# Second convolution run twice, with activations spilled as bytes, in place of the float32 spill of its output

A Trainium2 kernel in raw Bass, reviewed for correctness before it was run.

## The reference

~~~python
import numpy as np
import jax
import jax.numpy as jnp
def _softmax(x, axis=-1):
    return jax.nn.softmax(x, axis=axis)
def _gelu(x):
    return jax.nn.gelu(x, approximate=True)
def _silu(x):
    return jax.nn.silu(x)
def _sigmoid(x):
    return jax.nn.sigmoid(x)
def _layernorm(x, axis=-1, eps=1e-5):
    m = jnp.mean(x, axis=axis, keepdims=True)
    v = jnp.var(x, axis=axis, keepdims=True)
    return (x - m) / jnp.sqrt(v + eps)
def _scatter_add(tgt, idx, src, axis=0):
    return tgt.at[idx].add(src)
def _segment_sum(src, seg, n):
    return jax.ops.segment_sum(src, seg, n)
kernel_name = 'mk_conv_seq_d1_conv_nchw128_f72050'
def setup_inputs(seed: int = 0):
    np.random.seed(seed)
    _w = jnp.asarray
    def _rec_inputs():
        import jax
        import jax.numpy as jnp
        _gk = jax.random.key(seed)
        x = -0.0003957 + 1 * jax.random.normal(jax.random.fold_in(_gk, 1), (32, 128, 56, 56), jnp.float32)
        return x
    x = _rec_inputs()
    def _L0_conv_setup():
        import jax, jax.numpy as jnp
        import numpy as np
        WL_W = 8
        WL_A = 8
        EPS = 1e-05
        def _quant_ste(x, bits):
            n = float(2 ** (bits - 1) - 1)
            s = jnp.max(jnp.abs(x)) + 1e-12
            xq = jnp.round(x / s * n) / n * s
            return x + jax.lax.stop_gradient(xq - x)
        def _qconv(x, w):
            xq = _quant_ste(x, WL_A)
            wq = _quant_ste(w, WL_W)
            return jax.lax.conv_general_dilated(xq, wq, window_strides=(1, 1), padding=((1, 1), (1, 1)), dimension_numbers=('NCHW', 'OIHW', 'NCHW'))
        def _bn(x, gamma, beta):
            mean = jnp.mean(x, axis=(0, 2, 3), keepdims=True)
            var = jnp.var(x, axis=(0, 2, 3), keepdims=True)
            xn = (x - mean) * jax.lax.rsqrt(var + EPS)
            return xn * gamma[None, :, None, None] + beta[None, :, None, None]
        key = jax.random.key(seed)
        ks = jax.random.split(key, 3)
        B, C, H, W = (32, 128, 56, 56)
        return {'x': jax.random.normal(ks[0], (B, C, H, W), dtype=jnp.float32), 'w1': jax.random.normal(ks[1], (C, C, 3, 3), dtype=jnp.float32) * 0.05, 'gamma1': jnp.ones((C,), dtype=jnp.float32), 'beta1': jnp.zeros((C,), dtype=jnp.float32), 'w2': jax.random.normal(ks[2], (C, C, 3, 3), dtype=jnp.float32) * 0.05, 'gamma2': jnp.ones((C,), dtype=jnp.float32), 'beta2': jnp.zeros((C,), dtype=jnp.float32)}
    _L0_conv_all = _L0_conv_setup()
    _L0_conv_in = {k: v for k, v in _L0_conv_all.items() if k in ('w1', 'gamma1', 'beta1', 'w2', 'gamma2', 'beta2', )}
    del _L0_conv_all
    return {
        "x": x,
        "L0_conv_w1": _L0_conv_in["w1"],
        "L0_conv_gamma1": _L0_conv_in["gamma1"],
        "L0_conv_beta1": _L0_conv_in["beta1"],
        "L0_conv_w2": _L0_conv_in["w2"],
        "L0_conv_gamma2": _L0_conv_in["gamma2"],
        "L0_conv_beta2": _L0_conv_in["beta2"],
    }
def reference(x, L0_conv_w1, L0_conv_gamma1, L0_conv_beta1, L0_conv_w2, L0_conv_gamma2, L0_conv_beta2):
    import jax
    import jax.numpy as jnp
    def _L0_conv_ref(x, w1, gamma1, beta1, w2, gamma2, beta2):
        import jax, jax.numpy as jnp
        import numpy as np
        WL_W = 8
        WL_A = 8
        EPS = 1e-05
        def _quant_ste(x, bits):
            n = float(2 ** (bits - 1) - 1)
            s = jnp.max(jnp.abs(x)) + 1e-12
            xq = jnp.round(x / s * n) / n * s
            return x + jax.lax.stop_gradient(xq - x)
        def _qconv(x, w):
            xq = _quant_ste(x, WL_A)
            wq = _quant_ste(w, WL_W)
            return jax.lax.conv_general_dilated(xq, wq, window_strides=(1, 1), padding=((1, 1), (1, 1)), dimension_numbers=('NCHW', 'OIHW', 'NCHW'))
        def _bn(x, gamma, beta):
            mean = jnp.mean(x, axis=(0, 2, 3), keepdims=True)
            var = jnp.var(x, axis=(0, 2, 3), keepdims=True)
            xn = (x - mean) * jax.lax.rsqrt(var + EPS)
            return xn * gamma[None, :, None, None] + beta[None, :, None, None]
        identity = x
        out = _qconv(x, w1)
        out = _bn(out, gamma1, beta1)
        out = jax.nn.relu(out)
        out = _qconv(out, w2)
        out = _bn(out, gamma2, beta2)
        out = out + identity
        return jax.nn.relu(out)
    def _gn(v, G=32, eps=1e-5):
        B_, C_, H_, W_ = v.shape
        g = v.reshape(B_, G, C_ // G, H_, W_)
        m = jnp.mean(g, axis=(2, 3, 4), keepdims=True)
        s = jnp.var(g, axis=(2, 3, 4), keepdims=True)
        return ((g - m) / jnp.sqrt(s + eps)).reshape(v.shape)
    def _ln_c(v, eps=1e-6):
        m = jnp.mean(v, axis=1, keepdims=True)
        s = jnp.var(v, axis=1, keepdims=True)
        return (v - m) / jnp.sqrt(s + eps)
    def _ln_t(v, eps=1e-5):
        m = jnp.mean(v, axis=-1, keepdims=True)
        s = jnp.var(v, axis=-1, keepdims=True)
        return (v - m) / jnp.sqrt(s + eps)
    def _to_tokens(v):
        B_, C_, H_, W_ = v.shape
        return v.reshape(B_, C_, H_ * W_).transpose(0, 2, 1)
    def _from_tokens(t, like):
        B_, C_, H_, W_ = like.shape
        return t.transpose(0, 2, 1).reshape(B_, C_, H_, W_)
    x = _L0_conv_ref(x, L0_conv_w1, L0_conv_gamma1, L0_conv_beta1, L0_conv_w2, L0_conv_gamma2, L0_conv_beta2)
    return x
_drawn_inputs = setup_inputs
def setup_inputs(seed=0):
    import zlib
    import numpy as np
    out = dict(_drawn_inputs(seed))
    spreads = {'L0_conv_gamma1': (1.0, 0.2),
     'L0_conv_beta1': (0.0, 0.1),
     'L0_conv_gamma2': (1.0, 0.2),
     'L0_conv_beta2': (0.0, 0.1)}
    factors = {}
    for name, (base, spread) in spreads.items():
        noise = np.random.default_rng([zlib.crc32(name.encode()), seed]).standard_normal(out[name].shape)
        drawn = base * np.exp(spread * noise) if base else spread * noise
        out[name] = jnp.asarray(drawn.astype(out[name].dtype))
    for name, factor in factors.items():
        out[name] = (out[name] * factor).astype(out[name].dtype)
    return out
~~~

## The kernel before

This version passed the check below.

~~~python
from contextlib import ExitStack
import numpy as np
import concourse.bass as bass
from concourse import mybir
ALU = mybir.AluOpType
ACT = mybir.ActivationFunctionType
AX = mybir.AxisListType
F32 = mybir.dt.float32
BF16 = mybir.dt.bfloat16
RMAX = bass.bass_isa.ReduceOp.max
P = 128
LEVELS = 127.0
MAGIC = 12582912.0
TINY = 1e-12
EPS = 1e-5
G = 8
XS = 4
ROWS = 8
def conv_bn_block(nc, x, w1, gamma1, beta1, w2, gamma2, beta2, out):
    B, C, H, W = x.shape
    assert C == P and w1.shape == (P, P, 3, 3) and B % 8 == 0 and H % ROWS == 0
    HW = H * W
    CH = H // ROWS
    CN = ROWS * W
    NG = B // G
    TAPS = 9
    HP, WP = H + 2, W + 2
    BD, AD = 6, 2
    KEPT = NG - 1
    GA, GB, GC, GD = 0, KEPT, 2 * KEPT, 3 * KEPT
    x_d = x.rearrange("b c h w -> c b (h w)")
    w1_d, w2_d = (w.rearrange("o c h w -> o (c h w)") for w in (w1, w2))
    out_d = out.rearrange("b c h w -> c b (h w)")
    y1_d = nc.dram_tensor("y1_spill", (P, B, HW), F32, kind="Internal").ap()
    y2_d = nc.dram_tensor("y2_spill", (P, B, HW), F32, kind="Internal").ap()
    with ExitStack() as ctx:
        def sb(name, shape, dt):
            return ctx.enter_context(nc.sbuf_tensor(name, shape, dt))
        def sem(name):
            return ctx.enter_context(nc.semaphore(name))
        ring = sb("ring", [P, G, HW], F32)
        x_ring = sb("x_ring", [P, XS, HW], F32)
        quant = sb("quant", [P, 2, HP, WP], BF16)
        w_raw = sb("w_raw", [P, 2, P * TAPS], F32)
        w_q = sb("w_q", [P, 2, P * TAPS], BF16)
        w_t = sb("w_t", [P, 2, TAPS, P], BF16)
        ident = sb("ident", [P, P], BF16)
        stats = sb("stats", [P, G, CH, BD], F32)
        found = sb("found", [P, G, AD + 1], F32)
        moments = sb("moments", [P, B, AD + 1], F32)
        spread = sb("spread", [P, BD], F32)
        total = sb("total", [P, AD], F32)
        x_found = sb("x_found", [P, G], F32)
        x_max = sb("x_max", [P, B], F32)
        par = sb("par", [P, 4], F32)
        magic = sb("magic", [P, 1], F32)
        w_part = sb("w_part", [P, 2], F32)
        x_part = sb("x_part", [P, 1], F32)
        z_part = sb("z_part", [P, 1], F32)
        w_range = sb("w_range", [P, 2], F32)
        x_range = sb("x_range", [P, 1], F32)
        z_range = sb("z_range", [P, 1], F32)
        w_steps = sb("w_steps", [P, 2], F32)
        x_steps = sb("x_steps", [P, 1], F32)
        sink = sb("sink", [P, 1], F32)
        names = ("ge_zero", "sign1", "gamma1_abs", "within", "var", "unit", "var_eps", "root", "r", "rr", "scale1",
                 "shift1", "scale2", "shift2", "offset", "top", "z_steps", "z_scale", "z_bias")
        numbers = sb("numbers", [P, len(names)], F32)
        def v(name):
            k = names.index(name)
            return numbers[:, k:k + 1]
        bank = [ctx.enter_context(nc.psum_tensor(f"bank{c}", [P, 512], F32)) for c in range(CH)]
        loaded = [sem(f"loaded{j}") for j in range(G)]
        x_loaded = [sem(f"x_loaded{j}") for j in range(XS)]
        stored = [sem(f"stored{j}") for j in range(G)]
        w_loaded = sem("w_loaded")
        par_loaded = sem("par_loaded")
        ident_zero = sem("ident_zero")
        ident_ready = sem("ident_ready")
        const_ready = sem("const_ready")
        range_found = sem("range_found")
        part_max = sem("part_max")
        all_max = sem("all_max")
        w_rate = sem("w_rate")
        w_scaled = sem("w_scaled")
        w_rounded = sem("w_rounded")
        w_copied = sem("w_copied")
        rate_ready = sem("rate_ready")
        scaled = sem("scaled")
        q_ready = sem("q_ready")
        chunk_ready = sem("chunk_ready")
        evicted = sem("evicted")
        sum_done = sem("sum_done")
        relu_done = sem("relu_done")
        step = sem("step")
        var_ready = sem("var_ready")
        root = sem("root")
        aggregated = sem("aggregated")
        item_counted = sem("item_counted")
        kept = sem("kept")
        max_found = sem("max_found")
        block = ctx.enter_context(nc.Block())
        def first_image(group):
            return (group % NG) * G
        def load_target(group):
            return (group + 1) * 16
        @block.sync
        def _(sp):
            def load(src, group, j):
                sp.dma_start(ring[:, j:j + 1, :],
                             src[:, bass.ds(first_image(group) + j, 1), :]).then_inc(loaded[j], 16)
            for j in range(G):
                load(x_d, 0, j)
            with sp.Fori(1, NG) as i:
                for j in range(G):
                    sp.wait_ge(range_found, (i - 1) * G + j + 1)
                    load(x_d, i, j)
            def spill_and_load(n, first_group, dst, src):
                with sp.Fori(0, KEPT) as i:
                    for j in range(G):
                        item = n * B + i * G + j
                        sp.wait_ge(evicted, CH + (item + 1) * CH)
                        sp.dma_start(dst[:, bass.ds(first_image(first_group + i) + j, 1), :],
                                     ring[:, j:j + 1, :]).then_inc(stored[j], 16)
                        sp.wait_ge(item_counted, item + 1)
                        if n == 0:
                            sp.wait_ge(max_found, item + 1)
                        sp.wait_ge(stored[j], (n * KEPT + i + 1) * 16)
                        load(src, first_group + i + 1, j)
            spill_and_load(0, GB, y1_d, x_d)
            spill_and_load(1, GC, y2_d, y1_d)
            def identity(i, j, k):
                sp.dma_start(x_ring[:, k:k + 1, :],
                             x_d[:, bass.ds(first_image(GD + i) + j, 1), :]).then_inc(x_loaded[k], 16)
            def next_identity(i, j):
                sp.wait_ge(sum_done, i * G + j + 1)
                if j < G - XS:
                    identity(i, j + XS, j)
                else:
                    identity(i + 1, j + XS - G, j - (G - XS))
            for j in range(XS):
                identity(0, j, j)
            with sp.Fori(0, NG - 1) as i:
                for j in range(G):
                    next_identity(i, j)
                    sp.wait_ge(stored[j], (2 * KEPT + i + 1) * 16)
                    load(y2_d, GD + i + 1, j)
            for j in range(G - XS):
                next_identity(NG - 1, j)
            for j in range(G):
                sp.wait_ge(stored[j], (2 * KEPT + NG) * 16)
        @block.gpsimd
        def _(pool):
            nc.gpsimd.memset(ident[:], 0.0).then_inc(ident_zero, 1)
            pool.wait_ge(ident_zero, 1)
            nc.gpsimd.affine_select(out=ident[:], in_=ident[:], compare_op=ALU.not_equal, fill=1.0, base=0,
                                    pattern=[[-1, P]], channel_multiplier=1).then_inc(ident_ready, 1)
            pool.wait_ge(part_max, 1)
            nc.gpsimd.partition_all_reduce(w_range[:], w_part[:], P, RMAX).then_inc(all_max, 1)
            pool.wait_ge(part_max, 2)
            nc.gpsimd.partition_all_reduce(x_range[:], x_part[:], P, RMAX).then_inc(all_max, 1)
            pool.wait_ge(part_max, 3)
            nc.gpsimd.partition_all_reduce(z_range[:], z_part[:], P, RMAX).then_inc(all_max, 1)
        @block.tensor
        def _(pe):
            pe.wait_ge(ident_ready, 1)
            for n in range(2):
                pe.wait_ge(w_rounded, n + 1)
                taps = w_q[:, n, :].rearrange("p (c t) -> p t c", t=TAPS)
                for t in range(TAPS):
                    turned = bank[2 * n + t // 8][:].bitcast(BF16)
                    mm = pe.transpose(turned[:, (t % 8) * P:(t % 8 + 1) * P], taps[:, t, :], ident[:])
                mm.then_inc(chunk_ready, 1)
            def convolve(n):
                with pe.Fori(0, B // 2) as i:
                    for j in range(2):
                        item = n * B + i * 2 + j
                        pe.wait_ge(q_ready, item + 1)
                        for c in range(CH):
                            pe.wait_ge(evicted, item * CH + c + 1)
                            for t in range(TAPS):
                                ky, kx = t // 3, t % 3
                                mm = pe.matmul(bank[c][:, 0:CN], w_t[:, n, t, :],
                                               quant[:, j, c * ROWS + ky:c * ROWS + ky + ROWS, kx:kx + W],
                                               start=(t == 0), stop=(t == TAPS - 1))
                            mm.then_inc(chunk_ready, 1)
            pe.wait_ge(w_copied, 2)
            convolve(0)
            convolve(1)
        @block.scalar
        def _(act):
            act.dma_start(w_raw[:, 0, :], w1_d).then_inc(w_loaded, 16)
            act.dma_start(w_raw[:, 1, :], w2_d).then_inc(w_loaded, 16)
            for k, vec in enumerate((gamma1, beta1, gamma2, beta2)):
                act.dma_start(par[:, k:k + 1], vec.rearrange("(p o) -> p o", o=1)).then_inc(par_loaded, 16)
            act.wait_ge(w_rate, 1)
            for n in range(2):
                nc.scalar.activation(w_raw[:, n, :], w_raw[:, n, :], ACT.Identity, bias=magic[:],
                                     scale=w_steps[:, n:n + 1]).then_inc(w_scaled, 1)
            for n in range(2):
                act.wait_ge(chunk_ready, n + 1)
                nc.scalar.copy(w_t[:, n, 0:8, :], bank[2 * n][:].bitcast(BF16).rearrange("p (t o) -> p t o", o=P))
                last = nc.scalar.copy(w_t[:, n, 8, :], bank[2 * n + 1][:].bitcast(BF16)[:, 0:P])
                last.then_inc(w_copied, 1)
            act.wait_ge(w_copied, 2)
            nc.scalar.copy(sink[:], magic[:]).then_inc(evicted, CH)
            def scale_item(n, group, j):
                here = ring[:, j, :]
                act.wait_ge(loaded[j], load_target(group))
                if n == 0:
                    op = nc.scalar.activation(here, here, ACT.Identity, bias=magic[:], scale=x_steps[:])
                else:
                    op = nc.scalar.activation(here, here, ACT.Relu, bias=v("z_bias"), scale=v("z_scale"))
                op.then_inc(scaled, 1)
            def turn(n, first_group, i, last):
                for j in range(G):
                    if j + 1 < G:
                        scale_item(n, first_group + i, j + 1)
                    elif not last:
                        scale_item(n, first_group + i + 1, 0)
                    item = n * B + i * G + j
                    for c in range(CH):
                        act.wait_ge(chunk_ready, 2 + item * CH + c + 1)
                        nc.scalar.copy(ring[:, j, c * CN:(c + 1) * CN], bank[c][:, 0:CN]).then_inc(evicted, 1)
            for n, first_group in ((0, GB), (1, GC)):
                act.wait_ge(rate_ready, n + 1)
                scale_item(n, first_group, 0)
                with act.Fori(0, NG - 1) as i:
                    turn(n, first_group, i, False)
                turn(n, first_group, NG - 1, True)
                act.wait_ge(var_ready, n + 1)
                nc.scalar.activation(v("root"), v("var_eps"), ACT.Sqrt).then_inc(root, 1)
            act.wait_ge(rate_ready, 3)
            with act.Fori(0, NG) as i:
                for j in range(G):
                    here = ring[:, j:j + 1, :]
                    act.wait_ge(sum_done, i * G + j + 1)
                    nc.scalar.activation(here, here, ACT.Relu, bias=v("shift2")).then_inc(relu_done, 1)
                    act.wait_ge(relu_done, i * G + j + 1)
                    act.dma_start(out_d[:, bass.ds(first_image(GD + i) + j, 1), :], here).then_inc(stored[j], 16)
        @block.vector
        def _(dve):
            links = [0]
            def link(op):
                links[0] += 1
                op.then_inc(step, 1)
                dve.wait_ge(step, links[0])
            nc.vector.memset(magic[:], MAGIC)
            link(nc.vector.memset(quant[:], 0.0))
            dve.wait_ge(w_loaded, 32)
            nc.vector.tensor_reduce(w_part[:], w_raw[:], AX.X, ALU.max,
                                    apply_absolute_value=True).then_inc(part_max, 1)
            dve.wait_ge(par_loaded, 64)
            link(nc.vector.tensor_scalar(v("ge_zero"), par[:, 0:1], 0.0, None, ALU.is_ge))
            link(nc.vector.tensor_scalar(v("sign1"), v("ge_zero"), 2.0, -1.0, ALU.mult, ALU.add))
            link(nc.vector.tensor_tensor(v("gamma1_abs"), par[:, 0:1], v("sign1"), ALU.mult))
            dve.wait_ge(all_max, 1)
            link(nc.vector.tensor_scalar(w_range[:], w_range[:], TINY, None, ALU.add))
            link(nc.vector.reciprocal(w_steps[:], w_range[:]))
            nc.vector.tensor_scalar(w_steps[:], w_steps[:], LEVELS, None, ALU.mult).then_inc(w_rate, 1)
            def x_ranges(lo, hi):
                with dve.Fori(lo, hi) as i:
                    for j in range(G):
                        dve.wait_ge(loaded[j], load_target(i))
                        nc.vector.tensor_reduce(x_found[:, j:j + 1], ring[:, j, :], AX.X, ALU.max,
                                                apply_absolute_value=True).then_inc(range_found, 1)
                    dve.wait_ge(range_found, (i + 1) * G)
                    nc.vector.tensor_copy(x_max[:, bass.ds(i * G, G)], x_found[:]).then_inc(kept, 1)
                    dve.wait_ge(kept, i + 1)
            x_ranges(0, 1)
            dve.wait_ge(w_scaled, 1)
            nc.vector.tensor_scalar(w_q[:, 0, :], w_raw[:, 0, :], MAGIC, v("sign1"),
                                    ALU.subtract, ALU.mult).then_inc(w_rounded, 1)
            dve.wait_ge(w_scaled, 2)
            nc.vector.tensor_scalar(w_q[:, 1, :], w_raw[:, 1, :], MAGIC, None,
                                    ALU.subtract).then_inc(w_rounded, 1)
            x_ranges(1, NG)
            dve.wait_ge(kept, NG)
            nc.vector.tensor_reduce(x_part[:], x_max[:], AX.X, ALU.max).then_inc(part_max, 1)
            dve.wait_ge(all_max, 2)
            link(nc.vector.tensor_scalar(x_range[:], x_range[:], TINY, None, ALU.add))
            link(nc.vector.reciprocal(x_steps[:], x_range[:]))
            nc.vector.tensor_scalar(x_steps[:], x_steps[:], LEVELS, None, ALU.mult).then_inc(rate_ready, 1)
            def round_item(n, item, j, reuse=True):
                dve.wait_ge(scaled, item + 1)
                if reuse:
                    dve.wait_ge(chunk_ready, 2 + (item - 1) * CH)
                here = ring[:, j, :].rearrange("p (h w) -> p h w", w=W)
                inside = quant[:, j % 2, 1:H + 1, 1:W + 1]
                if n == 0:
                    op = nc.vector.tensor_scalar(inside, here, MAGIC, None, ALU.subtract)
                else:
                    op = nc.vector.tensor_scalar(inside, here, MAGIC, MAGIC, ALU.add, ALU.subtract)
                op.then_inc(q_ready, 1)
            def aggregate(j):
                nc.vector.bn_aggr(found[:, j, 0:AD],
                                  stats[:, j, :, :].rearrange("p c s -> p (c s)")).then_inc(aggregated, 1)
            def keep(n, i, lo, hi):
                nc.vector.tensor_copy(moments[:, bass.ds(i * G + lo, hi - lo), :],
                                      found[:, lo:hi, :]).then_inc(kept, 1)
            def turn(n, i, last):
                for j in range(G):
                    item = n * B + i * G + j
                    if j > 0:
                        dve.wait_ge(item_counted, item)
                    if j + 1 < G or not last:
                        round_item(n, item + 1, (j + 1) % G)
                    if j > 0:
                        aggregate(j - 1)
                    for c in range(CH):
                        dve.wait_ge(evicted, CH + item * CH + c + 1)
                        op = nc.vector.bn_stats(stats[:, j, c, :], ring[:, j, c * CN:(c + 1) * CN])
                    op.then_inc(item_counted, 1)
                    if n == 0:
                        nc.vector.tensor_reduce(found[:, j, AD:AD + 1], ring[:, j, :], AX.X,
                                                ALU.max).then_inc(max_found, 1)
                dve.wait_ge(item_counted, n * B + (i + 1) * G)
                if n == 0:
                    dve.wait_ge(max_found, (i + 1) * G)
                dve.wait_ge(aggregated, n * B + (i + 1) * G - 1)
                keep(n, i, 0, G - 1)
                aggregate(G - 1)
                dve.wait_ge(aggregated, n * B + (i + 1) * G)
                keep(n, i, G - 1, G)
                dve.wait_ge(kept, NG + 2 * (n * NG + i + 1))
            def batch_norm(n, gamma, beta, x_rng):
                dve.wait_ge(kept, NG + (n + 1) * 2 * NG)
                link(nc.vector.bn_stats(spread[:], moments[:, :, 0]))
                link(nc.vector.bn_aggr(total[:], spread[:]))
                link(nc.vector.tensor_reduce(v("within"), moments[:, :, 1], AX.X, ALU.add))
                link(nc.vector.scalar_tensor_tensor(v("var"), v("within"), 1.0 / B, total[:, 1:2], ALU.mult, ALU.add))
                link(nc.vector.tensor_scalar(v("unit"), x_rng, 1.0 / LEVELS, None, ALU.mult))
                link(nc.vector.tensor_scalar(v("unit"), v("unit"), w_range[:, n:n + 1], 1.0 / LEVELS,
                                             ALU.mult, ALU.mult))
                link(nc.vector.tensor_scalar(v("var_eps"), v("var"), v("unit"), v("unit"), ALU.mult, ALU.mult))
                op = nc.vector.tensor_scalar(v("var_eps"), v("var_eps"), EPS, None, ALU.add)
                op.then_inc(var_ready, 1)
                dve.wait_ge(root, n + 1)
                link(nc.vector.reciprocal(v("r"), v("root")))
                link(nc.vector.tensor_scalar(v("rr"), v("r"), v("r"), v("var_eps"), ALU.mult, ALU.mult))
                link(nc.vector.tensor_scalar(v("rr"), v("rr"), -0.5, 1.5, ALU.mult, ALU.add))
                link(nc.vector.tensor_scalar(v("r"), v("r"), v("rr"), v("unit"), ALU.mult, ALU.mult))
                link(nc.vector.tensor_tensor(v(f"scale{n + 1}"), v("r"), gamma, ALU.mult))
                link(nc.vector.tensor_tensor(v("offset"), total[:, 0:1], v(f"scale{n + 1}"), ALU.mult))
                link(nc.vector.tensor_tensor(v(f"shift{n + 1}"), beta, v("offset"), ALU.subtract))
            for n in range(2):
                dve.wait_ge(rate_ready, n + 1)
                round_item(n, n * B, 0, reuse=(n == 1))
                with dve.Fori(0, NG - 1) as i:
                    turn(n, i, False)
                turn(n, NG - 1, True)
                if n == 0:
                    batch_norm(0, v("gamma1_abs"), par[:, 1:2], x_range[:])
                    link(nc.vector.tensor_reduce(v("top"), moments[:, :, AD], AX.X, ALU.max))
                    link(nc.vector.tensor_scalar(v("top"), v("top"), v("scale1"), v("shift1"), ALU.mult, ALU.add))
                    nc.vector.tensor_scalar(z_part[:], v("top"), 0.0, None, ALU.max).then_inc(part_max, 1)
                    dve.wait_ge(all_max, 3)
                    link(nc.vector.tensor_scalar(z_range[:], z_range[:], TINY, None, ALU.add))
                    link(nc.vector.reciprocal(v("z_steps"), z_range[:]))
                    link(nc.vector.tensor_scalar(v("z_steps"), v("z_steps"), LEVELS, None, ALU.mult))
                    link(nc.vector.tensor_tensor(v("z_scale"), v("scale1"), v("z_steps"), ALU.mult))
                    nc.vector.tensor_tensor(v("z_bias"), v("shift1"), v("z_steps"), ALU.mult).then_inc(rate_ready, 1)
            batch_norm(1, par[:, 2:3], par[:, 3:4], z_range[:])
            nc.vector.tensor_copy(sink[:], v("shift2")).then_inc(rate_ready, 1)
            with dve.Fori(0, NG) as i:
                for j in range(G):
                    here = ring[:, j, :]
                    dve.wait_ge(loaded[j], load_target(GD + i))
                    dve.wait_ge(x_loaded[j % XS], (i * (G // XS) + j // XS + 1) * 16)
                    nc.vector.scalar_tensor_tensor(here, here, v("scale2"), x_ring[:, j % XS, :],
                                                   ALU.mult, ALU.add).then_inc(sum_done, 1)
def kernel(**inputs):
    import concourse.bacc as bacc
    from concourse.bass_utils import run_bass_kernel_spmd
    names = ["x", "L0_conv_w1", "L0_conv_gamma1", "L0_conv_beta1", "L0_conv_w2", "L0_conv_gamma2", "L0_conv_beta2"]
    nc = bacc.Bacc("TRN2", target_bir_lowering=False, num_devices=1)
    arrays, args = {}, []
    for name in names:
        a = np.ascontiguousarray(inputs[name])
        arrays[f"in_{name}"] = a
        args.append(nc.dram_tensor(f"in_{name}", a.shape, mybir.dt.from_np(a.dtype), kind="ExternalInput").ap())
    shape = arrays["in_x"].shape
    args.append(nc.dram_tensor("out_0", shape, F32, kind="ExternalOutput").ap())
    conv_bn_block(nc, *args)
    result = run_bass_kernel_spmd(nc, [arrays], core_ids=[0])
    return result.results[0]["out_0"]
~~~

## The change

The version drops the float32 spill of the second convolution's output. During the statistics pass it stores the quantized activations of the first 24 images as uint8 and takes batch statistics straight from PSUM, and it keeps the last eight outputs in `ring`. The final pass reloads the bytes and repeats those 24 convolutions. It adds the scaled result to the identity in `x_ring`, applies the ReLU, and interleaves the work with the eight kept images, so that TensorE work replaces DMA traffic.

~~~diff
--- before.py
+++ after.py
@@ -6,8 +6,9 @@
 ACT = mybir.ActivationFunctionType
 AX = mybir.AxisListType
 F32 = mybir.dt.float32
 BF16 = mybir.dt.bfloat16
+U8 = mybir.dt.uint8
 RMAX = bass.bass_isa.ReduceOp.max
 P = 128
 LEVELS = 127.0
 MAGIC = 12582912.0
@@ -26,22 +27,28 @@
     TAPS = 9
     HP, WP = H + 2, W + 2
     BD, AD = 6, 2
     KEPT = NG - 1
-    GA, GB, GC, GD = 0, KEPT, 2 * KEPT, 3 * KEPT
+    GA, GB, GC = 0, KEPT, 2 * KEPT
+    KEEPERS = tuple(range(0, G, G // (G // NG)))
+    AGAIN = tuple(j for j in range(G) if j not in KEEPERS)
+    NK, NA = len(KEEPERS), len(AGAIN)
+    assert NK * NG == G and NA * NG == KEPT * G and NA % 2 == 0
+    PARTS = ((0, (CH + 1) // 2), ((CH + 1) // 2, CH))
     x_d = x.rearrange("b c h w -> c b (h w)")
     w1_d, w2_d = (w.rearrange("o c h w -> o (c h w)") for w in (w1, w2))
     out_d = out.rearrange("b c h w -> c b (h w)")
     y1_d = nc.dram_tensor("y1_spill", (P, B, HW), F32, kind="Internal").ap()
-    y2_d = nc.dram_tensor("y2_spill", (P, B, HW), F32, kind="Internal").ap()
+    z8_d = nc.dram_tensor("z8_spill", (P, KEPT * G, HW), U8, kind="Internal").ap()
     with ExitStack() as ctx:
         def sb(name, shape, dt):
             return ctx.enter_context(nc.sbuf_tensor(name, shape, dt))
         def sem(name):
             return ctx.enter_context(nc.semaphore(name))
         ring = sb("ring", [P, G, HW], F32)
         x_ring = sb("x_ring", [P, XS, HW], F32)
         quant = sb("quant", [P, 2, HP, WP], BF16)
+        z8 = sb("z8", [P, 2, HW], U8)
         w_raw = sb("w_raw", [P, 2, P * TAPS], F32)
         w_q = sb("w_q", [P, 2, P * TAPS], BF16)
         w_t = sb("w_t", [P, 2, TAPS, P], BF16)
         ident = sb("ident", [P, P], BF16)
@@ -72,8 +79,10 @@
         bank = [ctx.enter_context(nc.psum_tensor(f"bank{c}", [P, 512], F32)) for c in range(CH)]
         loaded = [sem(f"loaded{j}") for j in range(G)]
         x_loaded = [sem(f"x_loaded{j}") for j in range(XS)]
         stored = [sem(f"stored{j}") for j in range(G)]
+        z8_stored = [sem(f"z8_stored{k}") for k in range(2)]
+        z8_loaded = [sem(f"z8_loaded{k}") for k in range(2)]
         w_loaded = sem("w_loaded")
         par_loaded = sem("par_loaded")
         ident_zero = sem("ident_zero")
         ident_ready = sem("ident_ready")
@@ -89,8 +98,9 @@
         scaled = sem("scaled")
         q_ready = sem("q_ready")
         chunk_ready = sem("chunk_ready")
         evicted = sem("evicted")
+        z8_ready = sem("z8_ready")
         sum_done = sem("sum_done")
         relu_done = sem("relu_done")
         step = sem("step")
         var_ready = sem("var_ready")
@@ -99,8 +109,12 @@
         item_counted = sem("item_counted")
         kept = sem("kept")
         max_found = sem("max_found")
         block = ctx.enter_context(nc.Block())
+        def inside(k):
+            return quant[:, k, 1:H + 1, 1:W + 1]
+        def bytes_of(k):
+            return z8[:, k, :].rearrange("p (h w) -> p h w", w=W)
         def first_image(group):
             return (group % NG) * G
         def load_target(group):
             return (group + 1) * 16
@@ -114,42 +128,54 @@
             with sp.Fori(1, NG) as i:
                 for j in range(G):
                     sp.wait_ge(range_found, (i - 1) * G + j + 1)
                     load(x_d, i, j)
-            def spill_and_load(n, first_group, dst, src):
-                with sp.Fori(0, KEPT) as i:
-                    for j in range(G):
-                        item = n * B + i * G + j
-                        sp.wait_ge(evicted, CH + (item + 1) * CH)
-                        sp.dma_start(dst[:, bass.ds(first_image(first_group + i) + j, 1), :],
-                                     ring[:, j:j + 1, :]).then_inc(stored[j], 16)
-                        sp.wait_ge(item_counted, item + 1)
-                        if n == 0:
-                            sp.wait_ge(max_found, item + 1)
-                        sp.wait_ge(stored[j], (n * KEPT + i + 1) * 16)
-                        load(src, first_group + i + 1, j)
-            spill_and_load(0, GB, y1_d, x_d)
-            spill_and_load(1, GC, y2_d, y1_d)
-            def identity(i, j, k):
-                sp.dma_start(x_ring[:, k:k + 1, :],
-                             x_d[:, bass.ds(first_image(GD + i) + j, 1), :]).then_inc(x_loaded[k], 16)
-            def next_identity(i, j):
-                sp.wait_ge(sum_done, i * G + j + 1)
-                if j < G - XS:
-                    identity(i, j + XS, j)
-                else:
-                    identity(i + 1, j + XS - G, j - (G - XS))
+            with sp.Fori(0, KEPT) as i:
+                for j in range(G):
+                    item = i * G + j
+                    sp.wait_ge(evicted, CH + (item + 1) * CH)
+                    sp.dma_start(y1_d[:, bass.ds(first_image(GB + i) + j, 1), :],
+                                 ring[:, j:j + 1, :]).then_inc(stored[j], 16)
+                    sp.wait_ge(item_counted, item + 1)
+                    sp.wait_ge(max_found, item + 1)
+                    sp.wait_ge(stored[j], (i + 1) * 16)
+                    load(x_d, GB + i + 1, j)
+            def identity(i, j):
+                image = (first_image(GC + KEPT) + i * NK + KEEPERS.index(j) if j in KEEPERS
+                         else (first_image(GC) + i * NA + AGAIN.index(j)) % B)
+                sp.dma_start(x_ring[:, j % XS:j % XS + 1, :],
+                             x_d[:, bass.ds(image, 1), :]).then_inc(x_loaded[j % XS], 16)
             for j in range(XS):
-                identity(0, j, j)
+                identity(0, j)
+            with sp.Fori(0, KEPT) as i:
+                for j in range(G):
+                    item = i * G + j
+                    sp.wait_ge(q_ready, B + item + 1)
+                    load(y1_d, GC + i + 1, j)
+                    sp.wait_ge(z8_ready, item + 1)
+                    sp.dma_start(z8_d[:, bass.ds(item, 1), :], z8[:, j % 2:j % 2 + 1, :]).then_inc(z8_stored[j % 2], 16)
+            def z8_load(i, k):
+                sp.dma_start(z8[:, k % 2:k % 2 + 1, :],
+                             z8_d[:, bass.ds(i * NA + k, 1), :]).then_inc(z8_loaded[k % 2], 16)
+            for k in range(2):
+                sp.wait_ge(z8_stored[k], KEPT * G // 2 * 16)
+            for k in range(2):
+                z8_load(0, k)
+            def turn(i, last):
+                for j in range(G):
+                    if j in AGAIN:
+                        k = AGAIN.index(j)
+                        if k + 2 < NA or not last:
+                            sp.wait_ge(q_ready, 2 * B + i * NA + k + 1)
+                            z8_load(i + (k + 2) // NA, (k + 2) % NA)
+                    if j + XS < G or not last:
+                        sp.wait_ge(stored[j], (KEPT + (i + 1) * len(PARTS)) * 16)
+                        identity(i + (j + XS) // G, (j + XS) % G)
             with sp.Fori(0, NG - 1) as i:
-                for j in range(G):
-                    next_identity(i, j)
-                    sp.wait_ge(stored[j], (2 * KEPT + i + 1) * 16)
-                    load(y2_d, GD + i + 1, j)
-            for j in range(G - XS):
-                next_identity(NG - 1, j)
+                turn(i, False)
+            turn(NG - 1, True)
             for j in range(G):
-                sp.wait_ge(stored[j], (2 * KEPT + NG) * 16)
+                sp.wait_ge(stored[j], (KEPT + NG * len(PARTS)) * 16)
         @block.gpsimd
         def _(pool):
             nc.gpsimd.memset(ident[:], 0.0).then_inc(ident_zero, 1)
             pool.wait_ge(ident_zero, 1)
@@ -170,12 +196,12 @@
                 for t in range(TAPS):
                     turned = bank[2 * n + t // 8][:].bitcast(BF16)
                     mm = pe.transpose(turned[:, (t % 8) * P:(t % 8 + 1) * P], taps[:, t, :], ident[:])
                 mm.then_inc(chunk_ready, 1)
-            def convolve(n):
-                with pe.Fori(0, B // 2) as i:
+            def convolve(n, first, items):
+                with pe.Fori(0, items // 2) as i:
                     for j in range(2):
-                        item = n * B + i * 2 + j
+                        item = first + i * 2 + j
                         pe.wait_ge(q_ready, item + 1)
                         for c in range(CH):
                             pe.wait_ge(evicted, item * CH + c + 1)
                             for t in range(TAPS):
@@ -184,10 +210,11 @@
                                                quant[:, j, c * ROWS + ky:c * ROWS + ky + ROWS, kx:kx + W],
                                                start=(t == 0), stop=(t == TAPS - 1))
                             mm.then_inc(chunk_ready, 1)
             pe.wait_ge(w_copied, 2)
-            convolve(0)
-            convolve(1)
+            convolve(0, 0, B)
+            convolve(1, B, B)
+            convolve(1, 2 * B, NA * NG)
         @block.scalar
         def _(act):
             act.dma_start(w_raw[:, 0, :], w1_d).then_inc(w_loaded, 16)
             act.dma_start(w_raw[:, 1, :], w2_d).then_inc(w_loaded, 16)
@@ -203,8 +230,12 @@
                 last = nc.scalar.copy(w_t[:, n, 8, :], bank[2 * n + 1][:].bitcast(BF16)[:, 0:P])
                 last.then_inc(w_copied, 1)
             act.wait_ge(w_copied, 2)
             nc.scalar.copy(sink[:], magic[:]).then_inc(evicted, CH)
+            def restore(i, k):
+                act.wait_ge(z8_loaded[k % 2], (i * (NA // 2) + k // 2 + 1) * 16)
+                act.wait_ge(chunk_ready, 2 + (2 * B + i * NA + k - 1) * CH)
+                nc.scalar.copy(inside(k % 2), bytes_of(k % 2)).then_inc(q_ready, 1)
             def scale_item(n, group, j):
                 here = ring[:, j, :]
                 act.wait_ge(loaded[j], load_target(group))
                 if n == 0:
@@ -217,28 +248,57 @@
                     if j + 1 < G:
                         scale_item(n, first_group + i, j + 1)
                     elif not last:
                         scale_item(n, first_group + i + 1, 0)
-                    item = n * B + i * G + j
-                    for c in range(CH):
-                        act.wait_ge(chunk_ready, 2 + item * CH + c + 1)
-                        nc.scalar.copy(ring[:, j, c * CN:(c + 1) * CN], bank[c][:, 0:CN]).then_inc(evicted, 1)
+                    if n == 0:
+                        item = i * G + j
+                        for c in range(CH):
+                            act.wait_ge(chunk_ready, 2 + item * CH + c + 1)
+                            nc.scalar.copy(ring[:, j, c * CN:(c + 1) * CN], bank[c][:, 0:CN]).then_inc(evicted, 1)
+                    elif not last:
+                        item = i * G + j
+                        act.wait_ge(q_ready, B + item + 1)
+                        if j >= 2:
+                            act.wait_ge(z8_stored[j % 2], (i * (G // 2) + j // 2) * 16)
+                        nc.scalar.copy(bytes_of(j % 2), inside(j % 2)).then_inc(z8_ready, 1)
+                if n == 1 and not last:
+                    for k in range(2):
+                        act.wait_ge(z8_stored[k], (i + 1) * (G // 2) * 16)
             for n, first_group in ((0, GB), (1, GC)):
                 act.wait_ge(rate_ready, n + 1)
                 scale_item(n, first_group, 0)
                 with act.Fori(0, NG - 1) as i:
                     turn(n, first_group, i, False)
                 turn(n, first_group, NG - 1, True)
+                if n == 1:
+                    restore(0, 0)
                 act.wait_ge(var_ready, n + 1)
                 nc.scalar.activation(v("root"), v("var_eps"), ACT.Sqrt).then_inc(root, 1)
+            def finish(i, j):
+                for part, (lo, hi) in enumerate(PARTS):
+                    if j in KEEPERS:
+                        act.wait_ge(sum_done, (i * NK + KEEPERS.index(j)) * len(PARTS) + part + 1)
+                    else:
+                        act.wait_ge(evicted, CH + (2 * B + i * NA + AGAIN.index(j)) * CH + hi)
+                    here = x_ring[:, j % XS:j % XS + 1, lo * CN:hi * CN]
+                    nc.scalar.activation(here, here, ACT.Relu, bias=v("shift2")).then_inc(relu_done, 1)
+                    act.wait_ge(relu_done, (i * G + j) * len(PARTS) + part + 1)
+                    act.dma_start(out_image(i, j, lo, hi), here).then_inc(stored[j], 16)
+            def out_image(i, j, lo, hi):
+                image = (first_image(GC + KEPT) + i * NK + KEEPERS.index(j) if j in KEEPERS
+                         else (first_image(GC) + i * NA + AGAIN.index(j)) % B)
+                return out_d[:, bass.ds(image, 1), lo * CN:hi * CN]
+            def last_turn(i, last):
+                for j in range(G):
+                    if j in AGAIN:
+                        k = AGAIN.index(j) + 1
+                        if k < NA or not last:
+                            restore(i + k // NA, k % NA)
+                    finish(i, j)
             act.wait_ge(rate_ready, 3)
-            with act.Fori(0, NG) as i:
-                for j in range(G):
-                    here = ring[:, j:j + 1, :]
-                    act.wait_ge(sum_done, i * G + j + 1)
-                    nc.scalar.activation(here, here, ACT.Relu, bias=v("shift2")).then_inc(relu_done, 1)
-                    act.wait_ge(relu_done, i * G + j + 1)
-                    act.dma_start(out_d[:, bass.ds(first_image(GD + i) + j, 1), :], here).then_inc(stored[j], 16)
+            with act.Fori(0, NG - 1) as i:
+                last_turn(i, False)
+            last_turn(NG - 1, True)
         @block.vector
         def _(dve):
             links = [0]
             def link(op):
@@ -285,37 +345,53 @@
                 dve.wait_ge(scaled, item + 1)
                 if reuse:
                     dve.wait_ge(chunk_ready, 2 + (item - 1) * CH)
                 here = ring[:, j, :].rearrange("p (h w) -> p h w", w=W)
-                inside = quant[:, j % 2, 1:H + 1, 1:W + 1]
                 if n == 0:
-                    op = nc.vector.tensor_scalar(inside, here, MAGIC, None, ALU.subtract)
+                    op = nc.vector.tensor_scalar(inside(j % 2), here, MAGIC, None, ALU.subtract)
                 else:
-                    op = nc.vector.tensor_scalar(inside, here, MAGIC, MAGIC, ALU.add, ALU.subtract)
+                    op = nc.vector.tensor_scalar(inside(j % 2), here, MAGIC, MAGIC, ALU.add, ALU.subtract)
                 op.then_inc(q_ready, 1)
             def aggregate(j):
                 nc.vector.bn_aggr(found[:, j, 0:AD],
                                   stats[:, j, :, :].rearrange("p c s -> p (c s)")).then_inc(aggregated, 1)
             def keep(n, i, lo, hi):
                 nc.vector.tensor_copy(moments[:, bass.ds(i * G + lo, hi - lo), :],
                                       found[:, lo:hi, :]).then_inc(kept, 1)
             def turn(n, i, last):
+                def counted(items):
+                    if n == 0:
+                        dve.wait_ge(item_counted, items)
+                    else:
+                        dve.wait_ge(evicted, CH + items * CH)
                 for j in range(G):
                     item = n * B + i * G + j
                     if j > 0:
-                        dve.wait_ge(item_counted, item)
+                        counted(item)
                     if j + 1 < G or not last:
+                        if n == 1 and j > 0 and not last:
+                            dve.wait_ge(z8_ready, i * G + j)
                         round_item(n, item + 1, (j + 1) % G)
                     if j > 0:
                         aggregate(j - 1)
                     for c in range(CH):
-                        dve.wait_ge(evicted, CH + item * CH + c + 1)
-                        op = nc.vector.bn_stats(stats[:, j, c, :], ring[:, j, c * CN:(c + 1) * CN])
-                    op.then_inc(item_counted, 1)
+                        in_slot = ring[:, j, c * CN:(c + 1) * CN]
+                        if n == 0:
+                            dve.wait_ge(evicted, CH + item * CH + c + 1)
+                            op = nc.vector.bn_stats(stats[:, j, c, :], in_slot)
+                        else:
+                            dve.wait_ge(chunk_ready, 2 + item * CH + c + 1)
+                            op = nc.vector.bn_stats(stats[:, j, c, :], bank[c][:, 0:CN])
+                            if last:
+                                op = nc.vector.tensor_copy(in_slot, bank[c][:, 0:CN])
+                            op.then_inc(evicted, 1)
                     if n == 0:
+                        op.then_inc(item_counted, 1)
                         nc.vector.tensor_reduce(found[:, j, AD:AD + 1], ring[:, j, :], AX.X,
                                                 ALU.max).then_inc(max_found, 1)
-                dve.wait_ge(item_counted, n * B + (i + 1) * G)
+                if n == 1 and not last:
+                    dve.wait_ge(z8_ready, (i + 1) * G)
+                counted(n * B + (i + 1) * G)
                 if n == 0:
                     dve.wait_ge(max_found, (i + 1) * G)
                 dve.wait_ge(aggregated, n * B + (i + 1) * G - 1)
                 keep(n, i, 0, G - 1)
@@ -361,15 +437,29 @@
                     link(nc.vector.tensor_tensor(v("z_scale"), v("scale1"), v("z_steps"), ALU.mult))
                     nc.vector.tensor_tensor(v("z_bias"), v("shift1"), v("z_steps"), ALU.mult).then_inc(rate_ready, 1)
             batch_norm(1, par[:, 2:3], par[:, 3:4], z_range[:])
             nc.vector.tensor_copy(sink[:], v("shift2")).then_inc(rate_ready, 1)
+            def add_identity(i, j):
+                x_slot = x_ring[:, j % XS, :]
+                dve.wait_ge(x_loaded[j % XS], (i * (G // XS) + j // XS + 1) * 16)
+                if j in KEEPERS:
+                    k = KEEPERS.index(j)
+                    for lo, hi in PARTS:
+                        here = x_slot[:, lo * CN:hi * CN]
+                        nc.vector.scalar_tensor_tensor(here, ring[:, i * NK + k, lo * CN:hi * CN], v("scale2"), here,
+                                                       ALU.mult, ALU.add).then_inc(sum_done, 1)
+                else:
+                    item = 2 * B + i * NA + AGAIN.index(j)
+                    for c in range(CH):
+                        here = x_slot[:, c * CN:(c + 1) * CN]
+                        dve.wait_ge(chunk_ready, 2 + item * CH + c + 1)
+                        nc.vector.scalar_tensor_tensor(here, bank[c][:, 0:CN], v("scale2"), here,
+                                                       ALU.mult, ALU.add).then_inc(evicted, 1)
+            def last_turn(i):
+                for j in range(G):
+                    add_identity(i, j)
             with dve.Fori(0, NG) as i:
-                for j in range(G):
-                    here = ring[:, j, :]
-                    dve.wait_ge(loaded[j], load_target(GD + i))
-                    dve.wait_ge(x_loaded[j % XS], (i * (G // XS) + j // XS + 1) * 16)
-                    nc.vector.scalar_tensor_tensor(here, here, v("scale2"), x_ring[:, j % XS, :],
-                                                   ALU.mult, ALU.add).then_inc(sum_done, 1)
+                last_turn(i)
 def kernel(**inputs):
     import concourse.bacc as bacc
     from concourse.bass_utils import run_bass_kernel_spmd
     names = ["x", "L0_conv_w1", "L0_conv_gamma1", "L0_conv_beta1", "L0_conv_w2", "L0_conv_gamma2", "L0_conv_beta2"]
~~~

## The check

The check is the build for the chip, then a run in the instruction-level simulator with its race detector on. The run must end, and the outputs must be finite and agree with the reference within bounds. The ways it can end:

A. it passes
B. a data race: two accesses to the same memory (SBUF, PSUM or DRAM) that nothing orders, a PSUM bank conflict among them
C. a semaphore race: a wait that different increments can meet, or an increment or clear that is not ordered with a wait and can change what the wait sees
D. deadlock or hang: instructions wait on each other for ever, whether the build finds the cycle, the simulator stops, or the run times out
E. NaN or inf turns up in an output or on the way
F. wrong values: finite, but they differ from the reference by more than the check allows
G. a read of memory that was never written or still holds another tile's data, or an access out of bounds
H. the build refuses the kernel: no space, an operand or instruction that the hardware rules do not allow, or a check of the builder such as low-precision accumulation
I. the chip stops the program with an error

## The review, before the run

**Constants.** `NG=4`, `KEPT=3`, `CH=7`. `KEEPERS` is (0, 4) and `AGAIN` is (1, 2, 3, 5, 6, 7), so `NK=2`, `NA=6` and the assertion holds. SBUF comes to about 191 KB per partition, which fits. Seven one-bank PSUM tensors are used.

**Image mapping.** The kept group is 9, images 8..15, in ring slots `i * NK + k`. Byte items 0..23 map to images 16..31 and then 0..7, which matches `(first_image(GC) + i * NA + ...) % B`. Safe.

**`z8` in the statistics pass.** ACT waits for `(i * (G // 2) + j // 2) * 16` on the slot's semaphore before reuse, and the end of each turn covers j = 0 and 1. SP sees 12 × 16 = 192 on both semaphores before it reloads. Safe.

**`quant` in the statistics pass.** Before DVE rounds into a half, it waits for the matmuls that read it (`chunk_ready`) and for the byte copy (`z8_ready`, `i * G + j`, or the wait at the turn's end). Safe.

**`ring`.** SP reloads a slot after `q_ready >= B + item + 1`, so scaling and rounding are finished. All `y1_d` stores were awaited earlier. In the last group the copy from PSUM follows that item's matmuls. Safe.

**`evicted`.** ACT makes the increments for items 0..31 and DVE makes them afterwards. DVE has waited for every ACT increment before its first, so the two sources are ordered. PE's `item * CH + c + 1` matches the initial credit of 7.

**`x_ring` and `stored`.** Each (i, j) makes two output DMAs. SP waits for `(KEPT + (i + 1) * 2) * 16` before reloading, and the final value is 11 × 16. No wait falls between the two parts. Safe.

**Final-pass progress.** `z8_load` for k+2 follows restore k. Restore k+1 needs only matmuls that precede what ACT has already finished. The last trip skips exactly the missing items. No cycle was found.

**Numerics.** Values 0..127 are exact in uint8 and bf16. `scalar_tensor_tensor` and `bn_stats` each read one PSUM tensor.

**`q_ready`, the place that deserves least trust.** It now has two producers. DVE's `round_item` makes increments 1..64 and ACT's `restore` makes the rest. PE waits for `q_ready >= item + 1`, so item 63 needs 64, meant to be DVE's rounding of item 63 into `quant[1]`.

ACT calls `restore(0, 0)` straight after the last scaling. Its waits are `z8_loaded[0] >= 16` and `chunk_ready >= 2 + 63 * 7 = 443`. The second means that items 0..62 are convolved, which frees `quant[0]`.

Neither wait implies that item 63 is rounded:
- PE's last chunk of item 62 needs `evicted >= 62 * 7 + 7 = 441`, the last eviction of item 61, and `q_ready >= 63`.
- DVE starts `round_item(1, 63, 7)` only after that same 441, through `counted(62)`.
- So PE can finish item 62 and ACT can restore item 64 while the rounding of item 63 is still outstanding.
- The last ACT turn contains only `scale_item` calls. The `z8_loaded` path goes through SP, whose waits stop at `q_ready` 56.

The value 64 can therefore be 63 DVE increments plus one from ACT. PE would then read `quant[1]` for item 63 before it is written. By likely timing DVE comes first, since PE spends a whole item of matmuls and ACT a full-image copy in between, so the numbers would probably be right. No wait imposes that order, though, and a detector that checks semaphore ordering should object. Later restores are safe, because `restore(0, 1)` waits for item 63's matmuls.

**Smaller doubt.** `ring[:, i * NK + k, ...]` indexes with a loop register directly, without `bass.ds`.

Chances: A 18%, B 8%, C 62%, D 3%, E 1%, F 2%, G 1%, H 4%, I 1%.

Forecast: C

## The result

The version failed with a semaphore race.

~~~text
SemaphoreRace: Activation (I-1829) increments semaphore 138:q_ready from 64 to 65 and is not ordered after PE (I-3876)'s wait for it >= 64, which can be met by DVE (I-3465) (incremented it to 64) and also by this update: on hardware the wait may pass after either.
~~~

## The repair

A later version passed the same check. Against the failing version:

~~~diff
--- before.py
+++ after.py
@@ -99,6 +99,7 @@
         q_ready = sem("q_ready")
         chunk_ready = sem("chunk_ready")
         evicted = sem("evicted")
+        restored = sem("restored")
         z8_ready = sem("z8_ready")
         sum_done = sem("sum_done")
         relu_done = sem("relu_done")
@@ -151,22 +152,8 @@
                     item = i * G + j
                     sp.wait_ge(q_ready, B + item + 1)
                     load(y1_d, GC + i + 1, j)
-                    sp.wait_ge(z8_ready, item + 1)
-                    sp.dma_start(z8_d[:, bass.ds(item, 1), :], z8[:, j % 2:j % 2 + 1, :]).then_inc(z8_stored[j % 2], 16)
-            def z8_load(i, k):
-                sp.dma_start(z8[:, k % 2:k % 2 + 1, :],
-                             z8_d[:, bass.ds(i * NA + k, 1), :]).then_inc(z8_loaded[k % 2], 16)
-            for k in range(2):
-                sp.wait_ge(z8_stored[k], KEPT * G // 2 * 16)
-            for k in range(2):
-                z8_load(0, k)
             def turn(i, last):
                 for j in range(G):
-                    if j in AGAIN:
-                        k = AGAIN.index(j)
-                        if k + 2 < NA or not last:
-                            sp.wait_ge(q_ready, 2 * B + i * NA + k + 1)
-                            z8_load(i + (k + 2) // NA, (k + 2) % NA)
                     if j + XS < G or not last:
                         sp.wait_ge(stored[j], (KEPT + (i + 1) * len(PARTS)) * 16)
                         identity(i + (j + XS) // G, (j + XS) % G)
@@ -197,11 +184,11 @@
                     turned = bank[2 * n + t // 8][:].bitcast(BF16)
                     mm = pe.transpose(turned[:, (t % 8) * P:(t % 8 + 1) * P], taps[:, t, :], ident[:])
                 mm.then_inc(chunk_ready, 1)
-            def convolve(n, first, items):
+            def convolve(n, first, items, input_ready, inputs_before):
                 with pe.Fori(0, items // 2) as i:
                     for j in range(2):
                         item = first + i * 2 + j
-                        pe.wait_ge(q_ready, item + 1)
+                        pe.wait_ge(input_ready, inputs_before + i * 2 + j + 1)
                         for c in range(CH):
                             pe.wait_ge(evicted, item * CH + c + 1)
                             for t in range(TAPS):
@@ -211,9 +198,9 @@
                                                start=(t == 0), stop=(t == TAPS - 1))
                             mm.then_inc(chunk_ready, 1)
             pe.wait_ge(w_copied, 2)
-            convolve(0, 0, B)
-            convolve(1, B, B)
-            convolve(1, 2 * B, NA * NG)
+            convolve(0, 0, B, q_ready, 0)
+            convolve(1, B, B, q_ready, B)
+            convolve(1, 2 * B, NA * NG, restored, 0)
         @block.scalar
         def _(act):
             act.dma_start(w_raw[:, 0, :], w1_d).then_inc(w_loaded, 16)
@@ -231,10 +218,16 @@
                 last.then_inc(w_copied, 1)
             act.wait_ge(w_copied, 2)
             nc.scalar.copy(sink[:], magic[:]).then_inc(evicted, CH)
-            def restore(i, k):
+            def z8_load(i, k):
+                act.dma_start(z8[:, k % 2:k % 2 + 1, :],
+                              z8_d[:, bass.ds(i * NA + k, 1), :]).then_inc(z8_loaded[k % 2], 16)
+            def restore(i, k, last=False):
                 act.wait_ge(z8_loaded[k % 2], (i * (NA // 2) + k // 2 + 1) * 16)
                 act.wait_ge(chunk_ready, 2 + (2 * B + i * NA + k - 1) * CH)
-                nc.scalar.copy(inside(k % 2), bytes_of(k % 2)).then_inc(q_ready, 1)
+                nc.scalar.copy(inside(k % 2), bytes_of(k % 2)).then_inc(restored, 1)
+                if k + 2 < NA or not last:
+                    act.wait_ge(restored, i * NA + k + 1)
+                    z8_load(i + (k + 2) // NA, (k + 2) % NA)
             def scale_item(n, group, j):
                 here = ring[:, j, :]
                 act.wait_ge(loaded[j], load_target(group))
@@ -260,6 +253,9 @@
                         if j >= 2:
                             act.wait_ge(z8_stored[j % 2], (i * (G // 2) + j // 2) * 16)
                         nc.scalar.copy(bytes_of(j % 2), inside(j % 2)).then_inc(z8_ready, 1)
+                        act.wait_ge(z8_ready, item + 1)
+                        act.dma_start(z8_d[:, bass.ds(item, 1), :],
+                                      z8[:, j % 2:j % 2 + 1, :]).then_inc(z8_stored[j % 2], 16)
                 if n == 1 and not last:
                     for k in range(2):
                         act.wait_ge(z8_stored[k], (i + 1) * (G // 2) * 16)
@@ -270,6 +266,8 @@
                     turn(n, first_group, i, False)
                 turn(n, first_group, NG - 1, True)
                 if n == 1:
+                    z8_load(0, 0)
+                    z8_load(0, 1)
                     restore(0, 0)
                 act.wait_ge(var_ready, n + 1)
                 nc.scalar.activation(v("root"), v("var_eps"), ACT.Sqrt).then_inc(root, 1)
@@ -292,7 +290,7 @@
                     if j in AGAIN:
                         k = AGAIN.index(j) + 1
                         if k < NA or not last:
-                            restore(i + k // NA, k % NA)
+                            restore(i + k // NA, k % NA, last)
                     finish(i, j)
             act.wait_ge(rate_ready, 3)
             with act.Fori(0, NG - 1) as i:
~~~

## Which parts matter

Each of these was run through the same check:

- only the part of the repair at lines 102 to 102 (from `z8_ready = sem("z8_ready")`) of the failing version: failed with a semaphore race, as before
- only the part of the repair at lines 263 to 263 (from `if n == 1 and not last:`) of the failing version: failed with a data race ("RaceCondition: Single-core race (core 0) / WRITE(z8_spill) without proper synchronization with prior op WRITE(z8_spill) that updates z8_stored0 to 16, but this WRITE only waited on z8_stored0 >= 0. Both are SDMA packets (numbered per (queue, engine) ring, over the whole run, in the order their producers registered them): prior is packets on HWDGE queue of Activation (qActDynamicHW) engines 0,1,2,3,4,5,6,7,8,9,10,11,12,13,14,15 (#6 on engine 0); current is packets on HWDGE queue of SP (qSPDynamicHW) engines 0,1,2,3,4,5,6,7,8,9,10,11,12,13,14,15 (#85 on en")
- the repair without its part at lines 204 to 204 (from `pe.wait_ge(q_ready, item + 1)`) of the failing version: deadlocked ("DeadlockException: Deadlock detected! / simulate(): machine quiescent with 7 timeline(s) still parked — deadlock: /   core 0 I-1846: parked on SemWait { wait: SyncWait { sync_type: semaphore, id: 140, ant_name: Some("evicted"), wait_mode: sem_ge_reg, wait_value: None, wait_reg: Some("Activation_tmp_1843") }, receive_overhead_ns: 8 }")
- the repair without its part at lines 263 to 263 (from `if n == 1 and not last:`) of the failing version: deadlocked ("DeadlockException: Deadlock detected! / simulate(): machine quiescent with 7 timeline(s) still parked — deadlock: /   core 0 I-1651: parked on SemWait { wait: SyncWait { sync_type: semaphore, id: 120, ant_name: Some("z8_stored0"), wait_mode: sem_ge_reg, wait_value: None, wait_reg: Some("Activation_tmp_1648") }, receive_overhead_ns: 8 }")
- the repair without its part at lines 273 to 295 (from `restore(0, 0)`) of the failing version: was refused by the build ("IndexError: For AP AP { tensor: Py(0x7fe576828680), offset: Int(0), ap: BoxedI64Pairs([[75264, 128], [3136, 24], [1, 3136]]), const_val: None, runtime_checks: RuntimeChecks(None), dep_tracking_offset: None }, index DynSlice(start=24, size=1, step=1), with start_max=24, for dimension 1 is out of range [0, 24). This range may be overly conservative - you can refine it with nc.s_assert_within/ge/le() /   line 296, in _: last_turn(NG - 1, True) /   line 291, in last_turn: restore(i + k // NA, k % NA)")

## Why

**Fault.** In the failing version `q_ready` is incremented by two engines. DVE's `round_item` makes increments 1 to 64. ACT's `restore` makes the later ones through `nc.scalar.copy(inside(k % 2), bytes_of(k % 2)).then_inc(q_ready, 1)`. PE takes both as one count with `pe.wait_ge(q_ready, item + 1)`.

**Order of events.** For item 63 PE waits for 64, meaning DVE's rounding into `quant[1]`.

- ACT reaches `restore(0, 0)` after its last scaling. Its waits are `z8_loaded[0] >= 16` and `chunk_ready >= 2 + 63 * 7 = 443`.
- The value 443 is the last chunk of item 62. PE comes to its wait for 64 only after issuing that chunk. The first `chunk_ready` value that proves the wait has passed is 444.
- DVE's rounding of item 63 waits for `scaled >= 64`, `chunk_ready >= 436` and `evicted >= 441`. Nothing makes ACT wait for that rounding.

So 64 can be reached by 64 DVE increments, or by 63 of DVE and one of ACT. In the simulated run DVE came first, and ACT then went "from 64 to 65". The tool objects because the other order is possible. I-1829 must be `restore(0, 0)`, as DVE makes exactly 64 increments and this is ACT's first.

Later restores do not repeat the fault. `restore(0, 1)` waits for 450, which is all of item 63.

**Contrast in the same code.** `evicted` also passes from ACT to DVE. There DVE has waited for `evicted` 231, ACT's last value, before its own first increment. That handover is unchanged in the version that passed.

**What removes the fault.**
- `restored = sem("restored")` and `.then_inc(restored, 1)` give ACT its own counter.
- `pe.wait_ge(input_ready, ...)`, with `convolve(1, 2 * B, NA * NG, restored, 0)`, makes PE use it for the repeated convolutions.

After that, only DVE can bring `q_ready` to 64. This is a cure. An early `restore(0, 0)` writes only `quant[0]`, which 443 shows to be free.

**What the runs of parts show.**
- The semaphore declaration alone changes nothing.
- Without the changed PE wait the kernel deadlocks. `q_ready` then stops at 64, and PE's wait for item 64 needs 65. In code order that wait comes before item 64's matmuls, which DVE needs before it adds to `evicted`, on which ACT is parked. The printed line shows only ACT; the rest of the chain is read from the code.
- Moving the byte stores and loads to ACT is a second, linked change. Added alone, the ACT store writes `z8_spill` beside SP's store, hence the data race. Left out, nobody stores, and ACT parks on `z8_stored0`. Leaving out the changed calls lets `restore` ask for index 24, outside `[0, 24)`. These three results come from cutting the move apart and show no further fault of the failing version.

SP's old `sp.wait_ge(q_ready, 2 * B + i * NA + k + 1)` could not stay once `restore` counts elsewhere, since `q_ready` ends at 64. Pointing it at `restored, i * NA + k + 1` would serve as well by the code, with the traffic left on SP (not run).

**Smaller repair (not run).** `act.wait_ge(q_ready, 2 * B)` just before `restore(0, 0)` would order ACT's first increment after DVE's last, as `evicted` already does. DVE needs nothing more from ACT for that rounding, so by the code no cycle arises.

**Not settled.** No run separates the new counter from the move to ACT, so whether the move is needed for the check is unknown.

## On a chip

By the code, wrong numbers are unlikely. If ACT's copy ended before DVE's rounding, PE's wait for 64 would pass early, while `quant[1]` still held item 61. PE's first matmul of item 63 also waits for `evicted >= 63 * 7 + 1 = 442`, though. That increment is the eviction of chunk 0 of item 62, and DVE issues it after the rounding in its own queue, with `bn_aggr` and `bn_stats` in between. The order of the data then rests on that second wait and not on `q_ready`; a change to either loop could remove it, and PE would then convolve stale values with no error. If the scaling of item 63 came late, its end could release both at once; at the rates in the Trainium skill's "ScalarE: Activation LUTs" and "VectorE: DVE Perf Modes", the copy of 3136 elements takes about 2.8 µs and the rounding about 3.3 µs at one element a cycle, or half that in a two-port mode. No chip run is shown, and the simulated run had DVE first.

## The review in hindsight

The forecast was right in letter, semaphore and item. The deciding step was to list both producers of `q_ready` and turn ACT's waits into numbers: "Neither wait implies that item 63 is rounded". From there the review reached the mixed count, "63 DVE increments plus one from ACT", which is what the tool reported. It also saw why `evicted`, which passes between the same two engines, is safe.

One supporting step is weaker than it reads: "since PE spends a whole item of matmuls and ACT a full-image copy in between". The review's own figures show that 441 can leave PE only the last chunk of item 62. If the load of item 63 is late, PE may already have finished item 62, and the end of the scaling then releases DVE's rounding and ACT's copy together. The time in between can shrink to the copy alone. What does hold the data back is a wait that the review did not apply to item 63: its "PE would then read `quant[1]` for item 63 before it is written" does not follow, because PE waits for `evicted` 442 before that item's first matmul, and DVE makes that increment after the rounding in its program order. The wait on `q_ready` stays ambiguous all the same, which is what the tool reported.

The doubt about `ring[:, i * NK + k, ...]` without `bass.ds` did not come true: the version was built and simulated, and the repair leaves the line as it was.

## What to carry to other kernels

When a change adds a second engine that increments an existing semaphore, find the last value the first engine owns and ask whether the second engine's first increment is ordered after it. A wait showing that a buffer half is free does not show that the other half has been filled. Give the new producer its own counter, and move to it every wait that counted the new producer's increments: leaving the PE wait on `q_ready` turned the repair into a deadlock.
